# First version: masked attention pooling with a per-row two-layer scorer, written in raw Bass as five engine programs with peeled head and tail steps around a hardware loop

A Trainium2 kernel in raw Bass, reviewed for correctness before it was run.

## The reference

~~~python
import numpy as np
import jax
import jax.numpy as jnp
def _softmax(x, axis=-1):
    return jax.nn.softmax(x, axis=axis)
def _gelu(x):
    return jax.nn.gelu(x, approximate=True)
def _silu(x):
    return jax.nn.silu(x)
def _sigmoid(x):
    return jax.nn.sigmoid(x)
def _layernorm(x, axis=-1, eps=1e-05):
    m = jnp.mean(x, axis=axis, keepdims=True)
    v = jnp.var(x, axis=axis, keepdims=True)
    return (x - m) / jnp.sqrt(v + eps)
def _scatter_add(tgt, idx, src, axis=0):
    return tgt.at[idx].add(src)
def _segment_sum(src, seg, n):
    return jax.ops.segment_sum(src, seg, n)
kernel_name = 'mk_rec_standalone_d1_rec_r8_ef249e'
def setup_inputs(seed: int=0):
    np.random.seed(seed)
    _w = jnp.asarray
    def _rec_inputs():
        import jax
        import jax.numpy as jnp
        _rk = jax.random.key(seed)
        r_q = -9.80646e-05 + 1.00041 * jax.random.normal(jax.random.fold_in(_rk, 1), (2048, 128), jnp.float32)
        r_k = -9.97791e-05 + 0.999858 * jax.random.normal(jax.random.fold_in(_rk, 2), (2048, 200, 128), jnp.float32)
        r_mask = jax.random.randint(jax.random.fold_in(_rk, 3), (2048, 200), 0, 2, jnp.int32)
        return (r_q, r_k, r_mask)
    r_q, r_k, r_mask = _rec_inputs()
    def _L0_rec_setup():
        import jax, jax.numpy as jnp
        import numpy as np
        B, L, D, H = (512, 200, 128, 64)
        NEG = -1000000000.0
        key = jax.random.key(seed)
        ks = jax.random.split(key, 6)
        q = jax.random.normal(ks[0], (B, D), dtype=jnp.float32)
        k = jax.random.normal(ks[1], (B, L, D), dtype=jnp.float32)
        mask = jax.random.randint(ks[2], (B, L), 0, 2, dtype=jnp.int32)
        W1 = jax.random.normal(ks[3], (4 * D, H), dtype=jnp.float32) * (1.0 / np.sqrt(4 * D))
        b1 = jnp.zeros((H,), dtype=jnp.float32)
        alpha = jnp.full((1,), 0.25, dtype=jnp.float32)
        W2 = jax.random.normal(ks[4], (H, 1), dtype=jnp.float32) * (1.0 / np.sqrt(H))
        b2 = jnp.zeros((1,), dtype=jnp.float32)
        return {'q': q, 'k': k, 'mask': mask, 'W1': W1, 'b1': b1, 'alpha': alpha, 'W2': W2, 'b2': b2}
    _L0_rec_all = _L0_rec_setup()
    _L0_rec_in = {k: v for k, v in _L0_rec_all.items() if k in ('W1', 'b1', 'alpha', 'W2', 'b2')}
    del _L0_rec_all
    return {'r_q': r_q, 'r_k': r_k, 'r_mask': r_mask, 'L0_rec_W1': _L0_rec_in['W1'], 'L0_rec_b1': _L0_rec_in['b1'], 'L0_rec_alpha': _L0_rec_in['alpha'], 'L0_rec_W2': _L0_rec_in['W2'], 'L0_rec_b2': _L0_rec_in['b2']}
def reference(r_q, r_k, r_mask, L0_rec_W1, L0_rec_b1, L0_rec_alpha, L0_rec_W2, L0_rec_b2):
    import jax
    import jax.numpy as jnp
    def _L0_rec_ref(q, k, mask, W1, b1, alpha, W2, b2):
        import jax, jax.numpy as jnp
        import numpy as np
        B, L, D, H = (512, 200, 128, 64)
        NEG = -1000000000.0
        qe = jnp.broadcast_to(q[:, None, :], k.shape)
        feat = jnp.concatenate([qe, k, qe - k, qe * k], axis=-1)
        h = feat @ W1 + b1
        h = jnp.where(h >= 0, h, alpha[0] * h)
        a = (h @ W2 + b2)[..., 0]
        a = jnp.where(mask == 0, jnp.float32(NEG), a)
        w = jax.nn.softmax(a, axis=-1)
        return jnp.einsum('bl,bld->bd', w, k)
    y = _L0_rec_ref(r_q, r_k, r_mask, L0_rec_W1, L0_rec_b1, L0_rec_alpha, L0_rec_W2, L0_rec_b2)
    return y
_drawn_inputs = setup_inputs
def setup_inputs(seed=0):
    import zlib
    import numpy as np
    out = dict(_drawn_inputs(seed))
    spreads = {'L0_rec_b1': (0.0, 0.275)}
    factors = {}
    for name, (base, spread) in spreads.items():
        noise = np.random.default_rng([zlib.crc32(name.encode()), seed]).standard_normal(out[name].shape)
        drawn = base * np.exp(spread * noise) if base else spread * noise
        out[name] = jnp.asarray(drawn.astype(out[name].dtype))
    for name, factor in factors.items():
        out[name] = (out[name] * factor).astype(out[name].dtype)
    return out
~~~

## The kernel

A first version; none has passed the check yet.

The kernel scores 200 keys per batch row with a small PReLU network, applies a masked softmax and returns the weighted sum of the keys. It folds the concatenated features into one per-row weight matrix, `weff = q * wp + wk`, plus a bias per row, so the keys are transposed once and multiplied once. Tiles of 16 rows run through eight key slots, the softmax runs on groups of four tiles, and pooling trails by `LAG` steps. One `step(n, s)` per engine serves the unrolled head, the `Fori` body and the unrolled tail.

~~~python
from contextlib import ExitStack
import concourse.bass as bass
from concourse import mybir
F32 = mybir.dt.float32
I32 = mybir.dt.int32
ALU = mybir.AluOpType
ACT = mybir.ActivationFunctionType
AX_X = mybir.AxisListType.X
P = 128
B, L, D, H = 2048, 200, 128, 64
SUB = 16
KP = P // SUB
J = L // KP
TILES = B // SUB
GT = 4
GB = GT * SUB
GROUPS = TILES // GT
SLOTS = 8
LAG = 5
PAIRS = SUB // 2
PHASES = 4
BATCH = 4
BATCHES = [(j, min(j + BATCH, J)) for j in range(0, J, BATCH)]
NB = len(BATCHES)
QUADS = 4
QP = P // QUADS
HALF_Q = QP // 2
NEG = -1000000000.0
POOL_CUTS = [0, 7, 13, 19, 25]
def ge(eng, sem, value):
    if not isinstance(value, int) or value > 0:
        eng.wait_ge(sem, value)
def run_steps(eng, step):
    for n in range(SLOTS):
        step(n, n)
    with eng.Fori(1, TILES // SLOTS - 1) as it:
        for s in range(SLOTS):
            step(it * SLOTS + s, s)
    for n in range(TILES - SLOTS, TILES + LAG + 1):
        step(n, n % SLOTS)
def inside(n, least, end):
    return not isinstance(n, int) or least <= n < end
def attention_pooling(nc, r_q, r_k, r_mask, W1, b1, alpha, W2, b2, out):
    k_tiles = r_k.rearrange("(n b) (i j) d -> n (b i) (j d)", b=SUB, i=KP)
    mask_rows = r_mask.rearrange("(g v c) l -> g c v l", v=HALF_Q, c=QUADS)
    out_rows = out.rearrange("(g s p) d -> g p s d", s=GT, p=SUB)
    probs_dram = nc.dram_tensor("probs_scratch", [B, L], F32, kind="Internal").ap()
    probs_rows = probs_dram.rearrange("(g v c) l -> g c v l", v=HALF_Q, c=QUADS)
    probs_tiles = probs_dram.rearrange("(g s b) (i j) -> g (b i) s j", s=GT, b=SUB, i=KP)
    with ExitStack() as ctx:
        def sb(name, shape, dt=F32):
            return ctx.enter_context(nc.sbuf_tensor(name, shape, dt))
        def ps(name, shape):
            return ctx.enter_context(nc.psum_tensor(name, shape, F32))
        def sem(name):
            return ctx.enter_context(nc.semaphore(name))
        keys = sb("keys", [P, SLOTS, J * D])
        keysT = sb("keysT", [P, 2, J * P])
        weff = sb("weff", [P, 2, SUB, H])
        weff_q = sb("weff_q", [P, SUB, H])
        hidden = sb("hidden", [P, 2, PAIRS // 2, L])
        act = sb("act", [P, 2, PAIRS // 2, L])
        masks = sb("masks", [P, 2, L], I32)
        masked = sb("masked", [P, 2, L], I32)
        logits = sb("logits", [P, L])
        expd = sb("expd", [P, L])
        probs = sb("probs", [P, 2, L])
        probs_k = sb("probs_k", [P, 2, GT, J])
        pool_w = sb("pool_w", [P, 2, J, SUB])
        parts = sb("parts", [P, 2, D])
        pooled = sb("pooled", [SUB, 2, GT * D])
        neg_max = sb("neg_max", [P, 1])
        exp_sum = sb("exp_sum", [P, 1])
        inv_sum = sb("inv_sum", [P, 1])
        ident = sb("ident", [P, P])
        own_b = sb("own_b", [P, SUB])
        quad_b = sb("quad_b", [P, SUB])
        neg = sb("neg", [P, L])
        q_sb = sb("q_sb", [P, B // P, D])
        qT = sb("qT", [P, B])
        w1 = sb("w1", [P, 4, H])
        wq_f = sb("wq_f", [P, H])
        wk_f = sb("wk_f", [P, H])
        wp_f = sb("wp_f", [P, H])
        wsum = sb("wsum", [P, 2, H])
        al = sb("al", [P, 1])
        sgn2 = sb("sgn2", [P, 1])
        sgn = sb("sgn", [P, 1])
        b1c = sb("b1c", [P, 1])
        b1s = sb("b1s", [P, 1])
        b2c = sb("b2c", [P, 1])
        w2c = sb("w2c", [P, 1])
        w2win = sb("w2win", [P, 2 * HALF_Q - 2])
        bias = sb("bias", [P, B // 2])
        trP = [ps(f"trP{x}", [P, BATCH * P]) for x in range(2)]
        hP = [ps(f"hP{x}", [P, 512]) for x in range(2)]
        scoreP = ps("scoreP", [P, 512])
        partP = ps("partP", [P, 512])
        pooledP = ps("pooledP", [P, 512])
        keys_in = [sem(f"keys_in{x}") for x in range(SLOTS)]
        mask_in = [sem(f"mask_in{x}") for x in range(2)]
        params_in = sem("params_in")
        consts_done = sem("consts_done")
        consts_base = sem("consts_base")
        psum_zeroed = sem("psum_zeroed")
        fold = sem("fold")
        qT_trans = sem("qT_trans")
        qT_done = sem("qT_done")
        bias_mm = sem("bias_mm")
        setup_done = sem("setup_done")
        trans_done = sem("trans_done")
        keysT_done = sem("keysT_done")
        weffq_done = sem("weffq_done")
        weff_done = sem("weff_done")
        main_done = sem("main_done")
        hidden_done = sem("hidden_done")
        act_done = sem("act_done")
        score_done = sem("score_done")
        logits_read = sem("logits_read")
        mask_ready = sem("mask_ready")
        logits_masked = sem("logits_masked")
        max_done = sem("max_done")
        exp_done = sem("exp_done")
        inv_done = sem("inv_done")
        probs_done = sem("probs_done")
        probs_out = sem("probs_out")
        probs_in = [sem(f"probs_in{x}") for x in range(2)]
        poolw_done = sem("poolw_done")
        part_done = sem("part_done")
        parts_done = sem("parts_done")
        pooled_done = sem("pooled_done")
        pooled_moved = sem("pooled_moved")
        out_done = [sem(f"out_done{x}") for x in range(2)]
        PARAMS = 9 * 16
        CONSTS = 4 + QUADS + 2
        block = ctx.enter_context(nc.Block())
        @block.sync
        def _(sp):
            def load_keys(n, s):
                sp.dma_start(keys[:, s, :], k_tiles[n]).then_inc(keys_in[s], 16)
            def load_mask(g, x):
                for c in range(QUADS):
                    sp.dma_start(masks[QP * c:QP * c + HALF_Q, x, :],
                                 mask_rows[g, c]).then_inc(mask_in[x], 16)
            sp.dma_start(w1[:], W1.rearrange("(c p) h -> p c h", p=P)).then_inc(params_in, 16)
            sp.dma_start(al[:], alpha.rearrange("(a b) -> a b", b=1).broadcast_to([P, 1])).then_inc(params_in, 16)
            sp.dma_start(b2c[:], b2.rearrange("(a b) -> a b", b=1).broadcast_to([P, 1])).then_inc(params_in, 16)
            for r in range(2):
                sp.dma_start(b1c[H * r:H * r + H, :], b1.rearrange("(a b) -> a b", b=1)).then_inc(params_in, 16)
                sp.dma_start(w2c[H * r:H * r + H, :], W2).then_inc(params_in, 16)
            q_v = r_q.rearrange("(t p) d -> p t d", p=P)
            load_keys(0, 0)
            for h in range(2):
                sp.dma_start(q_sb[:, 8 * h:8 * h + 8, :], q_v[:, 8 * h:8 * h + 8, :]).then_inc(params_in, 16)
            for n in range(1, SLOTS):
                load_keys(n, n)
                if n == 2:
                    sp.wait_ge(psum_zeroed, 1)
                    load_mask(0, 0)
                    load_mask(1, 1)
            def step(n, s):
                if s % GT == 0 and inside(n, GT, TILES + 1):
                    x = (s // GT + 1) % 2
                    g = n // GT - 1 if isinstance(n, int) else n_group(n, s) - 1
                    ge(sp, probs_done, g + 1)
                    for c in range(QUADS):
                        sp.dma_start(probs_rows[g, c],
                                     probs[QP * c:QP * c + HALF_Q, x, :]
                                     ).then_inc(probs_out, 16)
                    ge(sp, probs_out, (g + 1) * (16 * QUADS))
                    ge(sp, poolw_done, (g - 1) * GT)
                    sp.dma_start(probs_k[:, x, :, :], probs_tiles[g]).then_inc(probs_in[x], 16)
                if s % GT == 2 and inside(n, GT, TILES - GT):
                    x = (s // GT + 1) % 2
                    g = n // GT + 1 if isinstance(n, int) else n_group(n, s) + 1
                    ge(sp, mask_ready, g - 1)
                    load_mask(g, x)
                if inside(n, LAG, TILES - SLOTS + LAG):
                    ge(sp, part_done, n - LAG + 1)
                    load_keys(n - LAG + SLOTS, (s - LAG) % SLOTS)
                if (s - LAG) % GT == GT - 1 and inside(n, LAG + GT, TILES + LAG):
                    g = (n - LAG) // GT - 1 if isinstance(n, int) else n_group(n, s) - 2
                    x = ((s - LAG) // GT - 1) % 2
                    store(g, x)
            def n_group(n, s):
                return (n - s % GT) // GT
            def store(g, x):
                ge(sp, pooled_moved, g + 1)
                sp.dma_start(out_rows[g], pooled[:, x, :].rearrange("p (s d) -> p s d", s=GT)
                             ).then_inc(out_done[x], 16)
            run_steps(sp, step)
            store(GROUPS - 1, (GROUPS - 1) % 2)
            for x in range(2):
                sp.wait_ge(out_done[x], 16 * (GROUPS // 2))
        @block.gpsimd
        def _(pool):
            g_ = nc.gpsimd
            g_.memset(ident[:], 0.0).then_inc(consts_base, 1)
            g_.memset(own_b[:], 1.0).then_inc(consts_base, 1)
            g_.memset(quad_b[:], 0.0).then_inc(consts_base, 1)
            g_.memset(neg[:], NEG).then_inc(consts_done, 1)
            pool.wait_ge(consts_base, 3)
            g_.affine_select(out=ident[:], in_=ident[:], compare_op=ALU.not_equal, fill=1.0, base=0,
                             pattern=[[-1, P]], channel_multiplier=1).then_inc(consts_done, 1)
            g_.affine_select(out=own_b[:], in_=own_b[:], compare_op=ALU.is_ge, fill=0.0, base=0,
                             pattern=[[-KP, SUB]], channel_multiplier=1).then_inc(consts_base, 1)
            pool.wait_ge(consts_base, 4)
            g_.affine_select(out=own_b[:], in_=own_b[:], compare_op=ALU.is_ge, fill=0.0, base=KP - 1,
                             pattern=[[KP, SUB]], channel_multiplier=-1).then_inc(consts_done, 1)
            for c in range(QUADS):
                if c:
                    pool.wait_ge(consts_base, 4 + c)
                g_.affine_select(out=quad_b[:], in_=quad_b[:], compare_op=ALU.not_equal, fill=1.0,
                                 base=-QP * c, pattern=[[-1, SUB]], channel_multiplier=1
                                 ).then_inc(consts_base if c < QUADS - 1 else consts_done, 1)
            pool.wait_ge(setup_done, 1)
            def weights(n, x):
                if isinstance(n, int):
                    q_n = qT[:, n * SUB:(n + 1) * SUB]
                else:
                    q_n = qT[:, bass.ds(n * SUB, SUB)]
                ge(pool, weff_done, n)
                g_.tensor_tensor(weff_q[:], q_n.unsqueeze(2).broadcast_to([P, SUB, H]),
                                 wp_f[:].unsqueeze(1).broadcast_to([P, SUB, H]), ALU.mult
                                 ).then_inc(weffq_done, 1)
                ge(pool, weffq_done, n + 1)
                ge(pool, main_done, (n - 1) * PHASES)
                g_.tensor_tensor(weff[:, x, :, :], weff_q[:], wk_f[:].unsqueeze(1).broadcast_to([P, SUB, H]),
                                 ALU.add).then_inc(weff_done, 1)
            weights(0, 0)
            def step(n, s):
                if inside(n, LAG, TILES + LAG):
                    m, ms = n - LAG, (s - LAG) % SLOTS
                    x, sg = ms // GT % 2, ms % GT
                    if sg == 0:
                        pool.wait_ge(probs_in[x], probs_in_value(m, ms))
                    ge(pool, part_done, m - 1)
                    g_.tensor_tensor(pool_w[:, ms % 2, :, :],
                                     probs_k[:, x, sg, :].unsqueeze(2).broadcast_to([P, J, SUB]),
                                     own_b[:].unsqueeze(1).broadcast_to([P, J, SUB]), ALU.mult
                                     ).then_inc(poolw_done, 1)
                if inside(n, 0, TILES - 1):
                    weights(n + 1, (s + 1) % 2)
                if s % GT == 1 and inside(n, 0, TILES):
                    x = s // GT % 2
                    g = n // GT if isinstance(n, int) else (n - 1) // GT
                    pool.wait_ge(mask_in[x], (g // 2 + 1 if isinstance(n, int) else (n - s) // SLOTS + 1)
                                 * (16 * QUADS))
                    ge(pool, logits_masked, g - 1)
                    g_.tensor_scalar(masked[:, x, :], masks[:, x, :], 0, None, ALU.is_equal
                                     ).then_inc(mask_ready, 1)
            def probs_in_value(m, ms):
                return ((m - ms) // SLOTS + 1) * 16
            run_steps(pool, step)
        @block.scalar
        def _(act_e):
            a_ = nc.scalar
            act_e.wait_ge(setup_done, 1)
            def hidden_pairs(n, s, q):
                ge(act_e, main_done, n * PHASES + q + 1)
                for k in range(2):
                    u = 2 * q + k
                    a, v = u // (PAIRS // 2), u % (PAIRS // 2)
                    if v == 0:
                        ge(act_e, act_done, 2 * n + a - 1)
                    if isinstance(n, int):
                        bias_u = bias[:, n * PAIRS + u:n * PAIRS + u + 1]
                    else:
                        bias_u = bias[:, bass.ds(n * PAIRS + u, 1)]
                    a_.activation(hidden[:, a, v, :], hP[q % 2][:, k * L:(k + 1) * L], ACT.Identity,
                                  bias=bias_u).then_inc(hidden_done, 1)
            def step(n, s):
                if inside(n, LAG + 1, TILES + LAG + 1):
                    m, ms = n - LAG - 1, (s - LAG - 1) % SLOTS
                    ge(act_e, part_done, m + 1)
                    ge(act_e, pooled_done, m - 1)
                    a_.activation(parts[:, ms % 2, :], partP[:, 0:D], ACT.Copy).then_inc(parts_done, 1)
                for q in range(PHASES):
                    if inside(n, 0, TILES):
                        hidden_pairs(n, s, q)
                    if q == 1 and s % GT == 0 and inside(n, GT, TILES + 1):
                        g = n // GT - 1 if isinstance(n, int) else n // GT - 1
                        ge(act_e, max_done, g + 1)
                        ge(act_e, probs_done, g)
                        a_.activation(expd[:], logits[:], ACT.Exp, bias=neg_max[:], accum_out=exp_sum[:]
                                      ).then_inc(exp_done, 1)
                    if q == 1 and (s - LAG - 1) % GT == GT - 1 and inside(n, LAG + GT, TILES + LAG + 1):
                        ms = (s - LAG - 1) % SLOTS
                        g = (n - LAG - GT) // GT
                        x = ms // GT % 2
                        ge(act_e, pooled_done, (g + 1) * GT)
                        if isinstance(n, int):
                            ge(act_e, out_done[x], g // 2 * 16)
                        else:
                            act_e.wait_ge(out_done[x], out_value(n, s, ms))
                        a_.activation(pooled[:, x, :], pooledP[0:SUB, :], ACT.Copy).then_inc(pooled_moved, 1)
            def out_value(n, s, ms):
                return (n - LAG - 1 - ms) // SLOTS * 16
            run_steps(act_e, step)
        @block.vector
        def _(dve):
            v_ = nc.vector
            v_.memset(scoreP[:], 0.0)
            v_.memset(partP[:], 0.0)
            v_.memset(w2win[:], 0.0).then_inc(fold, 1)
            v_.memset(masks[:].rearrange("p a l -> p (a l)"), 0).then_inc(psum_zeroed, 1)
            dve.wait_ge(params_in, PARAMS)
            v_.tensor_scalar(sgn2[:], al[:], 1.0, 2.0, ALU.is_le, ALU.mult).then_inc(fold, 1)
            v_.tensor_tensor(wsum[:, 0, :], w1[:, 0, :], w1[:, 2, :], ALU.add).then_inc(fold, 1)
            v_.tensor_tensor(wsum[:, 1, :], w1[:, 1, :], w1[:, 2, :], ALU.subtract).then_inc(fold, 1)
            dve.wait_ge(fold, 4)
            v_.tensor_scalar(sgn[:], sgn2[:], 1.0, None, ALU.subtract).then_inc(fold, 1)
            dve.wait_ge(fold, 5)
            v_.tensor_scalar(wq_f[:], wsum[:, 0, :], sgn[:], None, ALU.mult)
            v_.tensor_scalar(wk_f[:], wsum[:, 1, :], sgn[:], None, ALU.mult)
            v_.tensor_scalar(wp_f[:], w1[:, 3, :], sgn[:], None, ALU.mult)
            v_.tensor_scalar(b1s[:], b1c[:], sgn[:], None, ALU.mult)
            for r in range(2):
                v_.tensor_scalar(w2win[H * r:H * r + H, HALF_Q - 2 + r:HALF_Q - 1 + r],
                                 w2c[H * r:H * r + H, :], sgn[H * r:H * r + H, :], None, ALU.mult
                                 ).then_inc(fold, 1)
            for t in range(B // P // BATCH):
                dve.wait_ge(qT_trans, t + 1)
                v_.tensor_copy(qT[:, t * BATCH * P:(t + 1) * BATCH * P], trP[t % 2][:]).then_inc(qT_done, 1)
            for c in range(2):
                dve.wait_ge(bias_mm, c + 1)
                v_.tensor_scalar(bias[:, c * 512:(c + 1) * 512], hP[c][:], b1s[:], None, ALU.add
                                 ).then_inc(fold, 1)
            dve.wait_ge(fold, 9)
            dve.wait_ge(consts_done, 4)
            v_.tensor_copy(sgn2[:], sgn[:]).then_inc(setup_done, 1)
            def move_batch(n, s, b):
                if b == 0:
                    ge(dve, main_done, (n - 1) * PHASES)
                ge(dve, trans_done, n * NB + b + 1)
                j0, j1 = BATCHES[b]
                v_.tensor_copy(keysT[:, s % 2, j0 * P:j1 * P], trP[(s * NB + b) % 2][:, 0:(j1 - j0) * P]
                               ).then_inc(keysT_done, 1)
            def activate(n, s, a):
                ge(dve, hidden_done, (2 * n + a + 1) * (PAIRS // 2))
                ge(dve, score_done, 2 * n + a - 1)
                h_ = hidden[:, a, :, :].rearrange("p v l -> p (v l)")
                v_.scalar_tensor_tensor(act[:, a, :, :].rearrange("p v l -> p (v l)"), h_, al[:], h_,
                                        ALU.mult, ALU.max).then_inc(act_done, 1)
            def mask_scores(g, x):
                ge(dve, score_done, (g + 1) * (2 * GT))
                ge(dve, exp_done, g)
                v_.tensor_scalar(logits[:].rearrange("p (i j) -> p j i", i=KP),
                                 scoreP[:, 0:L].rearrange("p (j i) -> p j i", i=KP), b2c[:], None, ALU.add
                                 ).then_inc(logits_read, 1)
                ge(dve, logits_read, g + 1)
                ge(dve, mask_ready, g + 1)
                v_.copy_predicated(logits[:], masked[:, x, :], neg[:]).then_inc(logits_masked, 1)
                ge(dve, logits_masked, g + 1)
                v_.tensor_reduce(neg_max[:], logits[:], AX_X, ALU.max, negate=True).then_inc(max_done, 1)
            def normalise(g, x):
                ge(dve, exp_done, g + 1)
                v_.reciprocal(inv_sum[:], exp_sum[:]).then_inc(inv_done, 1)
                ge(dve, inv_done, g + 1)
                ge(dve, probs_out, (g - 1) * (16 * QUADS))
                v_.tensor_scalar(probs[:, x, :], expd[:], inv_sum[:], None, ALU.mult).then_inc(probs_done, 1)
            for b in range(NB):
                move_batch(0, 0, b)
            def step(n, s):
                for q in range(PHASES):
                    if inside(n, 0, TILES - 1):
                        for b in range(2 * q, min(2 * q + 2, NB)):
                            move_batch(n + 1, (s + 1) % SLOTS, b)
                    if s % GT == 0 and inside(n, GT, TILES + 1):
                        g, x = n // GT - 1, (s // GT + 1) % 2
                        if q == 0:
                            mask_scores(g, x)
                        if q == 1:
                            normalise_after = (g, x)
                    if q % 2 and inside(n, 0, TILES):
                        activate(n, s, q // 2)
                    if q == 1 and s % GT == 0 and inside(n, GT, TILES + 1):
                        normalise(*normalise_after)
            run_steps(dve, step)
        @block.tensor
        def _(pe):
            t_ = nc.tensor
            pe.wait_ge(params_in, PARAMS)
            pe.wait_ge(consts_done, 4)
            for t in range(B // P):
                if t % BATCH == 0 and t >= 2 * BATCH:
                    pe.wait_ge(qT_done, t // BATCH - 1)
                mm = t_.transpose(trP[t // BATCH % 2][:, t % BATCH * P:(t % BATCH + 1) * P], q_sb[:, t, :],
                                  ident[:])
                if t % BATCH == BATCH - 1:
                    mm.then_inc(qT_trans, 1)
            pe.wait_ge(fold, 7)
            pe.wait_ge(qT_done, B // P // BATCH)
            for c in range(2):
                for r in range(2):
                    mm = t_.matmul(hP[c][H * r:H * r + H, :], wq_f[:],
                                   qT[:, 1024 * c:1024 * (c + 1)].rearrange("p (a r c) -> p r a c", r=2, c=QUADS)[:, r],
                                   start=True, stop=True)
                mm.then_inc(bias_mm, 1)
            def transpose_batch(n, s, b):
                if b == 0:
                    pe.wait_ge(keys_in[s], 16 if isinstance(n, int) and n < SLOTS else keys_value(n, s))
                ge(pe, keysT_done, n * NB + b - 1)
                j0, j1 = BATCHES[b]
                for j in range(j0, j1):
                    mm = t_.transpose(trP[(s * NB + b) % 2][:, (j - j0) * P:(j - j0 + 1) * P],
                                      keys[:, s, j * D:(j + 1) * D], ident[:])
                mm.then_inc(trans_done, 1)
            def keys_value(n, s):
                return ((n - s) // SLOTS + 1) * 16
            def first_layer(n, s, q):
                if q == 0:
                    ge(pe, keysT_done, (n + 1) * NB)
                    ge(pe, weff_done, n + 1)
                ge(pe, hidden_done, 2 * (n * PHASES + q - 1))
                kT = keysT[:, s % 2, :].rearrange("p (j c) -> p j c", j=J)
                for k in range(2):
                    for r in range(2):
                        b = 8 * (q // 2) + 4 * r + 2 * (q % 2) + k
                        mm = t_.matmul(hP[q % 2][H * r:H * r + H, k * L:(k + 1) * L], weff[:, s % 2, b, :],
                                       kT[:, :, b * KP:(b + 1) * KP], start=True, stop=True)
                mm.then_inc(main_done, 1)
            def second_layer(n, s, a):
                ge(pe, act_done, 2 * n + a + 1)
                if s % GT == 0 and a == 0:
                    ge(pe, logits_read, n // GT)
                t = 2 * (s % GT) + a
                for c in range(QUADS):
                    mm = t_.matmul(scoreP[QP * c:QP * c + HALF_Q, 0:L],
                                   w2win[:, HALF_Q - 2 - 2 * t:2 * HALF_Q - 2 - 2 * t],
                                   act[:, a, c, :], start=(t == 0), stop=(t == 2 * GT - 1))
                mm.then_inc(score_done, 1)
            def pool_keys(m, ms, q):
                if q == 0:
                    ge(pe, poolw_done, m + 1)
                    ge(pe, parts_done, m)
                for j in range(POOL_CUTS[q], POOL_CUTS[q + 1]):
                    c = j % QUADS
                    mm = t_.matmul(partP[QP * c:QP * c + SUB, 0:D], pool_w[:, ms % 2, j, :],
                                   keys[:, ms, j * D:(j + 1) * D], start=(j < QUADS), stop=(j + QUADS >= J))
                if q == PHASES - 1:
                    mm.then_inc(part_done, 1)
            def add_parts(m, ms):
                ge(pe, parts_done, m + 1)
                if ms % GT == 0:
                    ge(pe, pooled_moved, m // GT)
                t_.matmul(pooledP[0:SUB, (ms % GT) * D:(ms % GT + 1) * D], quad_b[:], parts[:, ms % 2, :],
                          start=True, stop=True).then_inc(pooled_done, 1)
            pe.wait_ge(setup_done, 1)
            for b in range(NB):
                transpose_batch(0, 0, b)
            def step(n, s):
                for q in range(PHASES):
                    if inside(n, 0, TILES - 1):
                        for b in range(2 * q, min(2 * q + 2, NB)):
                            transpose_batch(n + 1, (s + 1) % SLOTS, b)
                    if inside(n, 0, TILES):
                        first_layer(n, s, q)
                    if q == 0 and inside(n, 1, TILES + 1):
                        second_layer(n - 1, (s - 1) % SLOTS, 1)
                    if q == 2 and inside(n, 0, TILES):
                        second_layer(n, s, 0)
                    if q == 0 and inside(n, LAG + 1, TILES + LAG + 1):
                        add_parts(n - LAG - 1, (s - LAG - 1) % SLOTS)
                    if inside(n, LAG, TILES + LAG):
                        pool_keys(n - LAG, (s - LAG) % SLOTS, q)
            run_steps(pe, step)
_INS = ["r_q", "r_k", "r_mask", "L0_rec_W1", "L0_rec_b1", "L0_rec_alpha", "L0_rec_W2", "L0_rec_b2"]
def kernel(**inputs):
    import numpy as np
    import concourse.bacc as bacc
    from concourse.bass_utils import run_bass_kernel_spmd
    nc = bacc.Bacc("TRN2", target_bir_lowering=False, num_devices=1)
    arrays, args = {}, []
    for name in _INS:
        a = np.ascontiguousarray(inputs[name])
        arrays[f"in_{name}"] = a
        args.append(nc.dram_tensor(f"in_{name}", a.shape, mybir.dt.from_np(a.dtype), kind="ExternalInput").ap())
    args.append(nc.dram_tensor("out_rows", (B, D), F32, kind="ExternalOutput").ap())
    attention_pooling(nc, *args)
    r = run_bass_kernel_spmd(nc, [arrays], core_ids=[0])
    return r.results[0]["out_rows"]
~~~

## The check

The check is the build for the chip, then a run in the instruction-level simulator with its race detector on. The run must end, and the outputs must be finite and agree with the reference within bounds. The ways it can end:

A. it passes
B. a data race: two accesses to the same memory (SBUF, PSUM or DRAM) that nothing orders, a PSUM bank conflict among them
C. a semaphore race: a wait that different increments can meet, or an increment or clear that is not ordered with a wait and can change what the wait sees
D. deadlock or hang: instructions wait on each other for ever, whether the build finds the cycle, the simulator stops, or the run times out
E. NaN or inf turns up in an output or on the way
F. wrong values: finite, but they differ from the reference by more than the check allows
G. a read of memory that was never written or still holds another tile's data, or an access out of bounds
H. the build refuses the kernel: no space, an operand or instruction that the hardware rules do not allow, or a check of the builder such as low-precision accumulation
I. the chip stops the program with an error

## The review, before the run

**Space.** `keys` takes 100 KiB per partition, `keysT` 25 KiB, and everything together is near 189 KiB. That is below the roughly 208 KiB the Trainium skill's SBUF page gives as usable. Seven PSUM tensors take one bank each.

**Setup.** `PARAMS` is 9*16, and nine DMAs are issued. `consts_done` reaches 4 and `consts_base` reaches 7. `fold` reaches 5, then 7 after `w2win`, then 9 after the bias. In-place selects wait on `consts_base`. Safe.

**Algebra and layout.**
- The tile row is 8a+4r+v in `first_layer`, in the bias columns and in the `w2win` window (row 2t+r of quadrant c). They agree.
- Score columns run (j, i) and are permuted to l = 25i+j before masking.
- The sign trick covers alpha above 1.

**PSUM.**
- `trP` batch G waits `keysT_done >= G-1`, and `hP` phase p waits `hidden_done >= 2(p-1)`.
- `scoreP` is guarded by `logits_read`, `partP` by `parts_done`, and `pooledP` by `pooled_moved`.
- Accumulation groups open together in `scoreP` and `partP` sit in different quadrants. The PSUM page of the Trainium skill limits the clearing of written bits to bank and quadrant.
- Partitions 16–31 of each quadrant are memset, so whole-tile reads are initialised.

**SBUF rings.**
- `keysT` and `weff` wait `main_done >= 4(n-1)`.
- `pool_w` waits `part_done >= m-1`.
- `probs`, `probs_k`, `masks` and `masked` each wait for the group two back.
- Key slot reuse waits `part_done >= n-4`.

**Loop range.** The head covers n = 0..7, `Fori(1, 15)` covers 8..119, and the tail covers 120..133. `inside` returns True for every symbolic n, so each guard must hold from n = 8. The store guard does not: `inside(n, LAG + GT, TILES + LAG)` means n >= 9. Its phase test `(s - LAG) % GT == GT - 1` selects s = 0 and 4, so n = 8 runs.

**Output store, least trusted.** The two forms of the group index differ:
- Integer: `(n - LAG) // GT - 1` gives n/4 - 3 when n is a multiple of 4. At n = 12 that is g = 0.
- Symbolic: `n_group(n, s) - 2` gives n/4 - 2. At n = 12 that is g = 1.

The slot `x = ((s - LAG) // GT - 1) % 2` follows the integer form, so s = 0 gives 1 and s = 4 gives 0. Inside the loop x is therefore always the opposite of g % 2.

Trace:
- ScalarE moves group 0 into `pooled[:, 0]` at step 9 and group 1 into `pooled[:, 1]` at step 13.
- SP at n = 8 waits `pooled_moved >= 1`, then sends `pooled[:, 1, :]` to `out_rows[0]`. Nothing has written that slot.
- At step 13 ScalarE writes `pooled[:, 1, :]` behind `act_e.wait_ge(out_done[x], out_value(n, s, ms))`. The value is (13-6-7)//8*16 = 0.
- No wait on `out_done` orders that write after the DMA's read. It is a read and write of the same bytes that this semaphore does not order.

The short wait recurs. SP at n = 16 reads slot 1 again. ScalarE at step 21 waits only for 16 on `out_done[1]`, which the n = 8 store already supplied. Slot 1 stays one store short for the whole loop.

Slot 0 is ordered but carries the wrong group, since n = 12 sends group 0 to `out_rows[1]`. Slot 1 makes 17 stores against a final wait for 16.

**Deadlock.** The early store makes SP wait for ScalarE step n+1. Keys through n+3 and the masks needed are already issued, and the probabilities DMA precedes the store in the step. No cycle.

**How it shows.** The n = 8 read carries NaN. If the simulator rejects a DMA from unwritten memory, that read stops the run first. Wrong rows and NaN rows of the output would only be seen later. The race seems slightly more likely to be the first report, because a plain copy does no arithmetic on the NaN.

A 0.01, B 0.42, C 0.04, D 0.02, E 0.15, F 0.04, G 0.27, H 0.04, I 0.01

Forecast: B

## The result

The version read memory that it had not written, or went out of bounds.

~~~text
RuntimeError: Attempt to read data for sbuf tensor pooled (id: 20) accessed memory that's uninitialized
~~~

## The repair

A later version passed the same check. Against the failing version:

~~~diff
--- before.py
+++ after.py
@@ -31,13 +31,18 @@
     if not isinstance(value, int) or value > 0:
         eng.wait_ge(sem, value)
 def run_steps(eng, step):
-    for n in range(SLOTS):
-        step(n, n)
+    for s in range(SLOTS):
+        step(0, s)
     with eng.Fori(1, TILES // SLOTS - 1) as it:
         for s in range(SLOTS):
-            step(it * SLOTS + s, s)
+            step(it, s)
     for n in range(TILES - SLOTS, TILES + LAG + 1):
-        step(n, n % SLOTS)
+        step(n // SLOTS, n % SLOTS)
+def tile_at(it, s, back=0):
+    at = s - back
+    return it * SLOTS + at, at % SLOTS, it * (SLOTS // GT) + at // GT, at % GT
+def round_of(it, s, back=0):
+    return it + (s - back) // SLOTS
 def inside(n, least, end):
     return not isinstance(n, int) or least <= n < end
 def attention_pooling(nc, r_q, r_k, r_mask, W1, b1, alpha, W2, b2, out):
@@ -158,10 +163,10 @@
                     sp.wait_ge(psum_zeroed, 1)
                     load_mask(0, 0)
                     load_mask(1, 1)
-            def step(n, s):
+            def step(it, s):
+                n = tile_at(it, s)[0]
                 if s % GT == 0 and inside(n, GT, TILES + 1):
-                    x = (s // GT + 1) % 2
-                    g = n // GT - 1 if isinstance(n, int) else n_group(n, s) - 1
+                    g, x = tile_at(it, s, GT)[2], (s // GT + 1) % 2
                     ge(sp, probs_done, g + 1)
                     for c in range(QUADS):
                         sp.dma_start(probs_rows[g, c],
@@ -171,25 +176,18 @@
                     ge(sp, poolw_done, (g - 1) * GT)
                     sp.dma_start(probs_k[:, x, :, :], probs_tiles[g]).then_inc(probs_in[x], 16)
                 if s % GT == 2 and inside(n, GT, TILES - GT):
-                    x = (s // GT + 1) % 2
-                    g = n // GT + 1 if isinstance(n, int) else n_group(n, s) + 1
+                    g, x = tile_at(it, s)[2] + 1, (s // GT + 1) % 2
                     ge(sp, mask_ready, g - 1)
                     load_mask(g, x)
                 if inside(n, LAG, TILES - SLOTS + LAG):
                     ge(sp, part_done, n - LAG + 1)
                     load_keys(n - LAG + SLOTS, (s - LAG) % SLOTS)
-                if (s - LAG) % GT == GT - 1 and inside(n, LAG + GT, TILES + LAG):
-                    g = (n - LAG) // GT - 1 if isinstance(n, int) else n_group(n, s) - 2
-                    x = ((s - LAG) // GT - 1) % 2
-                    store(g, x)
-            def n_group(n, s):
-                return (n - s % GT) // GT
-            def store(g, x):
-                ge(sp, pooled_moved, g + 1)
-                sp.dma_start(out_rows[g], pooled[:, x, :].rearrange("p (s d) -> p s d", s=GT)
-                             ).then_inc(out_done[x], 16)
+                if (s - LAG - 1) % GT == GT - 1 and inside(n, LAG + GT, TILES + LAG + 1):
+                    g, x = tile_at(it, s, LAG + 1)[2], (s - LAG - 1) % SLOTS // GT
+                    ge(sp, pooled_moved, g + 1)
+                    sp.dma_start(out_rows[g], pooled[:, x, :].rearrange("p (s d) -> p s d", s=GT)
+                                 ).then_inc(out_done[x], 16)
             run_steps(sp, step)
-            store(GROUPS - 1, (GROUPS - 1) % 2)
             for x in range(2):
                 sp.wait_ge(out_done[x], 16 * (GROUPS // 2))
         @block.gpsimd
@@ -228,12 +226,13 @@
                 g_.tensor_tensor(weff[:, x, :, :], weff_q[:], wk_f[:].unsqueeze(1).broadcast_to([P, SUB, H]),
                                  ALU.add).then_inc(weff_done, 1)
             weights(0, 0)
-            def step(n, s):
+            def step(it, s):
+                n = tile_at(it, s)[0]
                 if inside(n, LAG, TILES + LAG):
-                    m, ms = n - LAG, (s - LAG) % SLOTS
-                    x, sg = ms // GT % 2, ms % GT
+                    m, ms, _, sg = tile_at(it, s, LAG)
+                    x = ms // GT % 2
                     if sg == 0:
-                        pool.wait_ge(probs_in[x], probs_in_value(m, ms))
+                        pool.wait_ge(probs_in[x], (round_of(it, s, LAG) + 1) * 16)
                     ge(pool, part_done, m - 1)
                     g_.tensor_tensor(pool_w[:, ms % 2, :, :],
                                      probs_k[:, x, sg, :].unsqueeze(2).broadcast_to([P, J, SUB]),
@@ -242,15 +241,11 @@
                 if inside(n, 0, TILES - 1):
                     weights(n + 1, (s + 1) % 2)
                 if s % GT == 1 and inside(n, 0, TILES):
-                    x = s // GT % 2
-                    g = n // GT if isinstance(n, int) else (n - 1) // GT
-                    pool.wait_ge(mask_in[x], (g // 2 + 1 if isinstance(n, int) else (n - s) // SLOTS + 1)
-                                 * (16 * QUADS))
+                    g, x = tile_at(it, s)[2], s // GT % 2
+                    pool.wait_ge(mask_in[x], (it + 1) * (16 * QUADS))
                     ge(pool, logits_masked, g - 1)
                     g_.tensor_scalar(masked[:, x, :], masks[:, x, :], 0, None, ALU.is_equal
                                      ).then_inc(mask_ready, 1)
-            def probs_in_value(m, ms):
-                return ((m - ms) // SLOTS + 1) * 16
             run_steps(pool, step)
         @block.scalar
         def _(act_e):
@@ -269,9 +264,10 @@
                         bias_u = bias[:, bass.ds(n * PAIRS + u, 1)]
                     a_.activation(hidden[:, a, v, :], hP[q % 2][:, k * L:(k + 1) * L], ACT.Identity,
                                   bias=bias_u).then_inc(hidden_done, 1)
-            def step(n, s):
+            def step(it, s):
+                n = tile_at(it, s)[0]
                 if inside(n, LAG + 1, TILES + LAG + 1):
-                    m, ms = n - LAG - 1, (s - LAG - 1) % SLOTS
+                    m, ms, _, _ = tile_at(it, s, LAG + 1)
                     ge(act_e, part_done, m + 1)
                     ge(act_e, pooled_done, m - 1)
                     a_.activation(parts[:, ms % 2, :], partP[:, 0:D], ACT.Copy).then_inc(parts_done, 1)
@@ -279,23 +275,17 @@
                     if inside(n, 0, TILES):
                         hidden_pairs(n, s, q)
                     if q == 1 and s % GT == 0 and inside(n, GT, TILES + 1):
-                        g = n // GT - 1 if isinstance(n, int) else n // GT - 1
+                        g = tile_at(it, s, GT)[2]
                         ge(act_e, max_done, g + 1)
                         ge(act_e, probs_done, g)
                         a_.activation(expd[:], logits[:], ACT.Exp, bias=neg_max[:], accum_out=exp_sum[:]
                                       ).then_inc(exp_done, 1)
                     if q == 1 and (s - LAG - 1) % GT == GT - 1 and inside(n, LAG + GT, TILES + LAG + 1):
-                        ms = (s - LAG - 1) % SLOTS
-                        g = (n - LAG - GT) // GT
+                        _, ms, g, _ = tile_at(it, s, LAG + 1)
                         x = ms // GT % 2
                         ge(act_e, pooled_done, (g + 1) * GT)
-                        if isinstance(n, int):
-                            ge(act_e, out_done[x], g // 2 * 16)
-                        else:
-                            act_e.wait_ge(out_done[x], out_value(n, s, ms))
+                        ge(act_e, out_done[x], round_of(it, s, LAG + 1) * 16)
                         a_.activation(pooled[:, x, :], pooledP[0:SUB, :], ACT.Copy).then_inc(pooled_moved, 1)
-            def out_value(n, s, ms):
-                return (n - LAG - 1 - ms) // SLOTS * 16
             run_steps(act_e, step)
         @block.vector
         def _(dve):
@@ -361,21 +351,20 @@
                 v_.tensor_scalar(probs[:, x, :], expd[:], inv_sum[:], None, ALU.mult).then_inc(probs_done, 1)
             for b in range(NB):
                 move_batch(0, 0, b)
-            def step(n, s):
+            def step(it, s):
+                n = tile_at(it, s)[0]
+                scored = s % GT == 0 and inside(n, GT, TILES + 1)
+                g, x = tile_at(it, s, GT)[2], (s // GT + 1) % 2
                 for q in range(PHASES):
                     if inside(n, 0, TILES - 1):
                         for b in range(2 * q, min(2 * q + 2, NB)):
                             move_batch(n + 1, (s + 1) % SLOTS, b)
-                    if s % GT == 0 and inside(n, GT, TILES + 1):
-                        g, x = n // GT - 1, (s // GT + 1) % 2
-                        if q == 0:
-                            mask_scores(g, x)
-                        if q == 1:
-                            normalise_after = (g, x)
+                    if q == 0 and scored:
+                        mask_scores(g, x)
                     if q % 2 and inside(n, 0, TILES):
                         activate(n, s, q // 2)
-                    if q == 1 and s % GT == 0 and inside(n, GT, TILES + 1):
-                        normalise(*normalise_after)
+                    if q == 1 and scored:
+                        normalise(g, x)
             run_steps(dve, step)
         @block.tensor
         def _(pe):
@@ -397,17 +386,15 @@
                                    qT[:, 1024 * c:1024 * (c + 1)].rearrange("p (a r c) -> p r a c", r=2, c=QUADS)[:, r],
                                    start=True, stop=True)
                 mm.then_inc(bias_mm, 1)
-            def transpose_batch(n, s, b):
+            def transpose_batch(n, s, rnd, b):
                 if b == 0:
-                    pe.wait_ge(keys_in[s], 16 if isinstance(n, int) and n < SLOTS else keys_value(n, s))
+                    pe.wait_ge(keys_in[s], (rnd + 1) * 16)
                 ge(pe, keysT_done, n * NB + b - 1)
                 j0, j1 = BATCHES[b]
                 for j in range(j0, j1):
                     mm = t_.transpose(trP[(s * NB + b) % 2][:, (j - j0) * P:(j - j0 + 1) * P],
                                       keys[:, s, j * D:(j + 1) * D], ident[:])
                 mm.then_inc(trans_done, 1)
-            def keys_value(n, s):
-                return ((n - s) // SLOTS + 1) * 16
             def first_layer(n, s, q):
                 if q == 0:
                     ge(pe, keysT_done, (n + 1) * NB)
@@ -420,10 +407,10 @@
                         mm = t_.matmul(hP[q % 2][H * r:H * r + H, k * L:(k + 1) * L], weff[:, s % 2, b, :],
                                        kT[:, :, b * KP:(b + 1) * KP], start=True, stop=True)
                 mm.then_inc(main_done, 1)
-            def second_layer(n, s, a):
+            def second_layer(n, s, g, a):
                 ge(pe, act_done, 2 * n + a + 1)
                 if s % GT == 0 and a == 0:
-                    ge(pe, logits_read, n // GT)
+                    ge(pe, logits_read, g)
                 t = 2 * (s % GT) + a
                 for c in range(QUADS):
                     mm = t_.matmul(scoreP[QP * c:QP * c + HALF_Q, 0:L],
@@ -440,28 +427,29 @@
                                    keys[:, ms, j * D:(j + 1) * D], start=(j < QUADS), stop=(j + QUADS >= J))
                 if q == PHASES - 1:
                     mm.then_inc(part_done, 1)
-            def add_parts(m, ms):
+            def add_parts(m, ms, g):
                 ge(pe, parts_done, m + 1)
                 if ms % GT == 0:
-                    ge(pe, pooled_moved, m // GT)
+                    ge(pe, pooled_moved, g)
                 t_.matmul(pooledP[0:SUB, (ms % GT) * D:(ms % GT + 1) * D], quad_b[:], parts[:, ms % 2, :],
                           start=True, stop=True).then_inc(pooled_done, 1)
             pe.wait_ge(setup_done, 1)
             for b in range(NB):
-                transpose_batch(0, 0, b)
-            def step(n, s):
+                transpose_batch(0, 0, 0, b)
+            def step(it, s):
+                n = tile_at(it, s)[0]
                 for q in range(PHASES):
                     if inside(n, 0, TILES - 1):
                         for b in range(2 * q, min(2 * q + 2, NB)):
-                            transpose_batch(n + 1, (s + 1) % SLOTS, b)
+                            transpose_batch(n + 1, (s + 1) % SLOTS, round_of(it, s, -1), b)
                     if inside(n, 0, TILES):
                         first_layer(n, s, q)
                     if q == 0 and inside(n, 1, TILES + 1):
-                        second_layer(n - 1, (s - 1) % SLOTS, 1)
+                        second_layer(n - 1, (s - 1) % SLOTS, tile_at(it, s, 1)[2], 1)
                     if q == 2 and inside(n, 0, TILES):
-                        second_layer(n, s, 0)
+                        second_layer(n, s, tile_at(it, s)[2], 0)
                     if q == 0 and inside(n, LAG + 1, TILES + LAG + 1):
-                        add_parts(n - LAG - 1, (s - LAG - 1) % SLOTS)
+                        add_parts(*tile_at(it, s, LAG + 1)[:3])
                     if inside(n, LAG, TILES + LAG):
                         pool_keys(n - LAG, (s - LAG) % SLOTS, q)
             run_steps(pe, step)
~~~

## Which parts matter

Each of these was run through the same check:

- only the part of the repair at lines 34 to 175 (from `for n in range(SLOTS):`) of the failing version: failed with a data race ("RaceCondition: Single-core race (core 0) / WRITE(weff_q) without proper synchronization with prior op READ(weff_q) which is Pool instruction #20, but this WRITE is only synchronized with Pool instructions through #19. / Prior Instruction I-399 :  PL TensorTensor wait:S[weffq_done]>=2 out=[dt.float32@weff_set+1024:[[2048, 128], [1, 1024]]] in=[dt.float32@weff_q_set:[[1024, 128], [1, 1024]], dt.float32@wk_f_set:[[64, 128], [0, 16], [1, 64]]] op=AluOpType.add  update:S[weff_done]++1")
- the repair without its part at lines 288 to 378 (from `ms = (s - LAG - 1) % SLOTS`) of the failing version: failed with a data race ("PsumBankConflict: PSUM bank conflict (core 0): DVE READ(trP0) and the earlier PE WRITE(trP0) both use PSUM bank 0, partitions 0-31, and nothing orders them: the earlier instruction is PE instruction #94 and engine DVE is only synchronized with PE instructions through #90. Two engines may not access one 2048-byte PSUM bank within the same 32-partition quadrant at the same time, reads included and whether or not their bytes overlap (here partitions 0-127 on PE and 0-127 on DVE): the bank is one single-ported RAM per partition and the hardware does not arbi")

## Why

**The fault.** `pooled` has one writer, ScalarE's `a_.activation(pooled[:, x, :], pooledP[0:SUB, :], ACT.Copy)`, and one reader, the DMA in `store`. Nothing clears it beforehand. The faulty lines are the block in SP's `step` that decides when to store, which group, and from which slot:

- `if (s - LAG) % GT == GT - 1 and inside(n, LAG + GT, TILES + LAG):` selects s = 0 and s = 4. The head calls n = 0 and n = 4 fail n >= 9. `inside` is True for every symbolic n, so the first loop trip stores at n = 8, where the integer test would refuse it.
- `n_group(n, s) - 2` gives g = 0 there. The integer form `(n - LAG) // GT - 1` would give -1. At n = 12 the two give 1 and 0.
- `x = ((s - LAG) // GT - 1) % 2` follows the integer form. At s = 0, (-5)//4 = -2, so x = (-3) % 2 = 1.

**Order of events.** SP at n = 8 waits for `pooled_moved >= 1`. ScalarE meets that at step 9, where ms = 3 and x = 0, by writing `pooled[:, 0, :]`. SP then reads `pooled[:, 1, :]`.

Slot 1 is first written at ScalarE step 13. That write needs `part_done >= 8`, from PE's step 12. PE's step 11 must first transpose tile 12, whose keys SP loads in its step 9, after the store in code order. So the store is always issued before slot 1's first write, and it reads unwritten memory. The message names only the tensor; the trip comes from this count.

**The cure.** The new store block uses phase `(s - LAG - 1) % GT == GT - 1`, so s = 1 and s = 5, starting at n = 9. It takes `tile_at(it, s, LAG + 1)[2]` as the group and `(s - LAG - 1) % SLOTS // GT` as the slot. ScalarE's copy runs in the same numbered step with the same group and slot.

At it = 1, s = 1 gives group 0 and slot 0; s = 5 gives group 1 and slot 1. With the bound raised to `TILES + LAG + 1`, n = 9 to 133 makes 32 stores, 16 per slot. The trailing `store(GROUPS - 1, ...)` is therefore dropped.

This corrects what is stored; it does not merely fill the buffer. It also removes the extra slot-1 store (17 against a wait for 16) and the mismatched rows. By the count above, the failing run stopped at its first store, before any of these could be reported.

**The rest of the repair.** Passing `(it, s)` to every engine, `tile_at`, `round_of`, the explicit `g` and `rnd` arguments and the regrouped DVE step give the same values as before wherever they are used, by hand count. They do not bear on this fault.

**The partial runs.** Neither isolates the store.

- Lines 34 to 175 alone change `run_steps` but stop before the store block. The Pool engine's old `step(n, s)` then receives 0 as its tile in every head call. `weights(1, ...)` repeats with a wait for `weff_done >= 1`, already met by `weights(0, 0)`, hence the `weff_q` race.
- The repair without lines 288 to 378 leaves DVE's old `step` taking the round for the tile. It waits for transposes already counted, which fits the `trP0` conflict.

Both faults come from mixing the two calling conventions. They show only that the convention must change everywhere at once.

**Smallest repair, not run.** Keep the old convention. In SP use the new phase and bounds, `g = (n - LAG - GT) // GT` as ScalarE already does, and `x = (s - LAG - 1) % SLOTS // GT`; drop the trailing store. No run shows this alone passes.

## On a chip

By the code, yes: the first loop store would send whatever bytes lie in slot 1 to `out_rows[0]`, and the later loop stores take the slot opposite to their group, so groups 0 to 26 would be left wrong. Nothing in the code would stop the program over it. No chip run is shown.

## The review in hindsight

The review named the cause and chose another letter. It worked out the two forms of the group index, the store at n = 8 that `inside` lets through, and x = 1. It said of the slot: "Nothing has written that slot." It also wrote that a rejected read "stops the run first".

The step that went wrong is the last one: "The race seems slightly more likely to be the first report, because a plain copy does no arithmetic on the NaN." That assumes the check on unwritten memory needs arithmetic on the value. The message shows that the read itself is refused.

The review had the read before the write, and the code confirms that order. `load_keys` for tile 12 stands in SP step 9, behind the store at n = 8, and ScalarE's step-13 write depends on that load through PE. So the bad read is always issued before the step-13 write. What the review left open was whether the simulator refuses such a read, which the kernel's code does not say, and there it leaned the wrong way.

## What to carry to other kernels

Where one step function serves peeled calls and a hardware loop, a bound that is skipped for symbolic indices must be checked by hand at the first loop trip, and the integer and symbolic forms of each index compared at one number. Check that the reader of a ring slot derives group and slot as its writer does. When one bad access is an unwritten read and may also be half of a race, work out which comes first in time: here the read itself stopped the run. When a repair changes a shared calling convention, a partial application can fail for the mixture alone and says little about the original fault.
